# A change to a kernel

A Trainium2 kernel in Tile for eight cores. Each change is traced through the code before it is run; then its result is given, and at the end why.

## The inputs

From the reference program:

~~~python
kernel_name = 'mk_sandwich_d1_jaxref_r8_baf5f8'
~~~

The reference program's inputs, by name, type and shape, before any split over the cores:

~~~text
L0_attn_x: bfloat16 [4, 1024, 128]
L0_attn_w_qkv: bfloat16 [384, 128]
L0_attn_w_out: bfloat16 [128, 128]
L0_attn_sorf_signs: bfloat16 [16, 4, 3, 64]
L0_attn_sorf_scales: bfloat16 [16, 4, 64]
L0_ffn_gate_w: bfloat16 [8, 128]
L0_ffn_gate_b: bfloat16 [8]
L0_ffn_w1: bfloat16 [8, 128, 512]
L0_ffn_b1: bfloat16 [8, 512]
L0_ffn_w2: bfloat16 [8, 512, 128]
L0_ffn_b2: bfloat16 [8, 128]
~~~

## The kernel

This version passes the check below.

~~~python
import numpy as np
import ml_dtypes
import concourse.bass as bass
import concourse.tile as tile
from concourse import mybir
from concourse.libnrt import (
    PhysicalAddress,
    get_dma_mask_from_physical,
    logical_to_physical_core_id,
)
F32 = mybir.dt.float32
BF16 = mybir.dt.bfloat16
ACT = mybir.ActivationFunctionType
OP = mybir.AluOpType
AX = mybir.AxisListType
POOL = mybir.EngineType.Pool
NT = 512
NJ = 4
NH = 16
HD = 8
NM = 32
NE = 8
def input_shard_spec():
    return {"L0_attn_x": (("core_a", "core_b"), "hbm", None)}
def _hadamard(n):
    h = np.array([[1.0]])
    while h.shape[0] < n:
        h = np.block([[h, h], [h, -h]])
    return h
def _consts():
    packs = []
    for group in (_const_a(), _const_b()):
        cols, parts, off = {}, [], 0
        for name, arr in group:
            full = np.zeros((128, arr.shape[1]), np.float32)
            full[: arr.shape[0]] = arr
            cols[name] = (off, arr.shape[1], arr.shape[0])
            off += arr.shape[1]
            parts.append(full)
        packs.append((cols, np.concatenate(parts, axis=1).astype(ml_dtypes.bfloat16)))
    return packs
def _const_a():
    return [("ident", np.eye(128)), ("center", np.eye(128) - 1.0 / 128)]
def _const_b():
    h64 = _hadamard(64)
    e16 = np.zeros((NH, 128))
    e16[np.arange(128) // HD, np.arange(128)] = 1.0
    hmask = np.zeros((128, NH))
    hmask[np.arange(128), np.arange(128) // HD] = 1.0
    smask = np.zeros((128, 4, 9))
    for p in range(128):
        smask[p, p // NM, :] = 1.0
    return [
        ("e16", e16),
        ("h64", h64),
        ("h8rep", np.tile(h64[:, :HD], (1, NH))),
        ("hmask", hmask),
        ("hmaskS", hmask / 4096.0),
        ("smask", np.tile(smask.reshape(128, 36), (1, 4))),
    ]
def _rope():
    freqs = 10000.0 ** (-np.arange(0, HD, 2, dtype=np.float64) / HD)
    out = np.zeros((2, 128, 2, NT), np.float32)
    j, p = np.meshgrid(np.arange(NJ), np.arange(128), indexing="ij")
    sign = np.where(np.arange(128) % 2 == 0, -1.0, 1.0)[:, None]
    for half in range(2):
        pos = np.maximum(half * NT + 4 * p.ravel() + j.ravel() - 1, 0)
        d = np.arange(128) % HD
        ang = freqs[d // 2][:, None] * pos[None, :]
        out[half, :, 0] = np.cos(ang)
        out[half, :, 1] = sign * np.sin(ang)
    return out.reshape(2, 128, 2 * NT).astype(ml_dtypes.bfloat16)
def _route(arm, rank):
    base = arm.logical - arm.logical % 8
    src = arm.pa.phys
    dst = logical_to_physical_core_id(base + rank, arm.node_id_4, trn_type="TRN2")
    pa = PhysicalAddress.from_phys(dst)
    return pa.pnc, pa.rid, get_dma_mask_from_physical(src, dst)
STAGES = (
    [(e, 0, 2) for e in range(8)]
    + [(e, 2, 2) for e in range(6)]
    + [(6, 2, 1), (6, 3, 1), (7, 2, 1), (7, 3, 1)]
)
def kernel(tc, ins, outs):
    nc = tc.nc
    x_d = ins["L0_attn_x"]
    out_d = outs[0]
    (colsA, packA), (colsB, packB) = _consts()
    packA_d = nc.inline_tensor(packA, name="cpacka")
    packB_d = nc.inline_tensor(packB, name="cpackb")
    rope_d = nc.inline_tensor(_rope(), name="ropetab")
    zrow_d = nc.inline_tensor(np.zeros((1, NE * 512), ml_dtypes.bfloat16), name="zrow")
    with (
        tc.sbuf_pool(name="w", bufs=1) as wp,
        tc.sbuf_pool(name="s", bufs=1) as sp,
        tc.sbuf_pool(name="h", bufs=8) as hp,
        tc.psum_pool(name="ps", bufs=8) as pp,
        tc.manual_schedule(
            engines={POOL, mybir.EngineType.PE, mybir.EngineType.Activation, mybir.EngineType.DVE}
        ),
    ):
        def sb(shape, dt, name):
            return sp.tile(shape, dt, name=name)
        def ps(shape, dt=F32, name="b"):
            return pp.tile(shape, dt, name=name, tag="b")
        srx = wp.tile([128, 2, 144], BF16, name="srx")
        gbuf = [wp.tile([128, 8, 256], BF16, name=f"gbuf{h}") for h in range(2)]
        with tc.collective(
            replica_groups=[list(range(8))], shared_outs=[srx[:], gbuf[0][:], gbuf[1][:]], sems=4
        ) as cc:
            wkv = wp.tile([128, 2, 128], BF16, name="wkv")
            nc.scalar.dma_start(
                out=wkv[:], in_=ins["L0_attn_w_qkv"][128:384, :].rearrange("(t o) e -> o t e", t=2)
            )
            cstA = wp.tile([128, packA.shape[1]], BF16, name="cstA")
            nc.sync.dma_start(out=cstA[:], in_=packA_d[:, :])
            x_sb = wp.tile([128, NJ, 128], BF16, name="x_sb")
            nc.sync.dma_start(
                out=x_sb[:],
                in_=x_d.rearrange("c l e -> (c l) e").rearrange("(p j) e -> p j e", j=NJ),
            )
            cstB = wp.tile([128, packB.shape[1]], BF16, name="cstB")
            nc.scalar.dma_start(out=cstB[:], in_=packB_d[:, :])
            sg = wp.tile([NH, 192], BF16, name="sg")
            nc.scalar.dma_start(
                out=sg[:],
                in_=ins["L0_attn_sorf_signs"][:, 0, :, :].rearrange("h k p -> h (k p)"),
            )
            gx = wp.tile([128, NM], BF16, name="gx")
            nc.gpsimd.dma_start(
                out=gx[:],
                in_=ins["L0_attn_sorf_scales"][:, 0:1, 0:NM].broadcast_to([NH, HD, NM]),
            )
            s1b = wp.tile([128, 1], BF16, name="s1b")
            nc.gpsimd.dma_start(
                out=s1b[:], in_=ins["L0_attn_sorf_signs"][:, 0, 0:1, 0:HD].rearrange("h o d -> h d o")
            )
            wq = wp.tile([128, 128], BF16, name="wq")
            nc.sync.dma_start(out=wq[:], in_=ins["L0_attn_w_qkv"][0:128, :])
            half = nc.sync.partition_id() % 2
            rope = wp.tile([128, 2, NT], BF16, name="rope")
            nc.sync.dma_start(
                out=rope[:].rearrange("p a t -> p (a t)"),
                in_=rope_d[bass.ds(half, 1), :, :].rearrange("o p t -> (o p) t"),
            )
            wo = wp.tile([128, 128], BF16, name="wo")
            nc.sync.dma_start(out=wo[:], in_=ins["L0_attn_w_out"][:, :])
            gw = wp.tile([NE, 128], BF16, name="gw")
            nc.sync.dma_start(out=gw[:], in_=ins["L0_ffn_gate_w"][:, :])
            gbc = wp.tile([NE, 1], BF16, name="gbc")
            nc.sync.dma_start(out=gbc[:], in_=ins["L0_ffn_gate_b"].rearrange("(e o) -> e o", o=1))
            b2r = wp.tile([NE, 128], BF16, name="b2r")
            nc.sync.dma_start(out=b2r[:], in_=ins["L0_ffn_b2"][:, :])
            wl = wp.tile([128, NE, 512], BF16, name="wl")
            w1 = [wp.tile([128, 2, 512], BF16, name=f"w1_{i}") for i in range(4)]
            w2 = [wp.tile([128, 2, 4, 128], BF16, name=f"w2_{i}") for i in range(4)]
            for i in range(4):
                e2 = slice(2 * i, 2 * i + 2)
                nc.sync.dma_start(
                    out=w1[i][0:127], in_=ins["L0_ffn_w1"][e2, 0:127, :].rearrange("e d h -> d e h")
                )
                nc.sync.dma_start(out=w1[i][127:128], in_=ins["L0_ffn_b1"][e2, :].unsqueeze(0))
                if i == 0:
                    nc.sync.dma_start(
                        out=wl[127:128], in_=zrow_d[:, :].rearrange("o (e h) -> o e h", e=NE)
                    )
                if i % 2 == 0:
                    e4 = slice(2 * i, 2 * i + 4)
                    nc.sync.dma_start(
                        out=wl[0:127, e4, :],
                        in_=ins["L0_ffn_w1"][e4, 127:128, :].rearrange("e o h -> o e h").broadcast_to([127, 4, 512]),
                    )
            def fold(e, engine):
                w = w1[e // 2][:, e % 2, :]
                engine.tensor_tensor(w, w, wl[:, e, :], op=OP.subtract)
            def C(name):
                tile_, cols = (cstA, colsA) if name in colsA else (cstB, colsB)
                o, n, r = cols[name]
                return tile_[0:r, o : o + n]
            ident = C("ident")
            zero = sb([128, NT], BF16, "zero")
            nc.vector.memset(zero[:], 0.0)
            def spin(n):
                pz = ps([128, NT])
                for _ in range(n):
                    nc.tensor.matmul(pz[:], lhsT=zero[:, 0:128], rhs=zero[:], start=True, stop=True)
            spin(6)
            warm = sb([128, 1], F32, "warm")
            nc.vector.memset(warm[:], 0.0)
            nc.scalar.activation(warm[:], warm[:], ACT.Exp)
            mhalf = sb([128, NJ], F32, "mhalf")
            nc.gpsimd.memset(mhalf[:], -0.5)
            identf = sb([128, 128], F32, "identf")
            nc.gpsimd.tensor_copy(identf[:], ident)
            def rstd(var, n, name):
                ve = sb([128, n], F32, name + "_ve")
                nc.vector.tensor_scalar(ve[:], var, 1e-5, None, op0=OP.add)
                r = sb([128, n], F32, name)
                nc.gpsimd.tensor_tensor(r[:], ve[:], mhalf[:, 0:n], op=OP.pow)
                return r
            pt = ps([128, 2, 128], BF16)
            for t in range(2):
                nc.tensor.transpose(pt[:, t, :], wkv[:, t, :], ident)
            wT = sb([128, 2, 128], BF16, "wT")
            nc.scalar.copy(wT[:], pt[:])
            px = ps([128, NJ, 128], BF16)
            for j in range(NJ):
                nc.tensor.transpose(px[:, j, :], x_sb[:, j, :], ident)
            def swapped(out, w):
                wp_ = w.rearrange("p (i two) -> p i two", two=2)
                op_ = out.rearrange("p (i two) -> p i two", two=2)
                for two in range(2):
                    nc.tensor.matmul(
                        op_[:, :, two], lhsT=C("center"), rhs=wp_[:, :, 1 - two], start=True, stop=True
                    )
            pc = ps([128, 256])
            nc.tensor.matmul(
                pc[:], lhsT=C("center"), rhs=wT[:].rearrange("p t o -> p (t o)"), start=True, stop=True
            )
            psw = ps([128, 128])
            swapped(psw[:], wT[:, 0, :])
            st = sb([128, NJ, 6], F32, "st")
            mv = sb([128, NJ, 2], F32, "mv")
            xT = sb([128, NJ, 128], BF16, "xT")
            for j in range(NJ):
                nc.vector.bn_stats(st[:, j, :], x_sb[:, j, :])
            nc.vector.tensor_copy(xT[:], px[:])
            for j in range(NJ):
                nc.vector.bn_aggr(mv[:, j, :], st[:, j, :])
            wch = sb([128, 256], BF16, "wch")
            nc.scalar.copy(wch[:], pc[:])
            wsw = sb([128, 128], BF16, "wsw")
            nc.scalar.copy(wsw[:], psw[:])
            xTf = xT[:].rearrange("p j t -> p (j t)")
            vxe = sb([128, NJ], F32, "vxe")
            nc.vector.tensor_scalar(vxe[:], mv[:, :, 1], 1e-5, None, op0=OP.add)
            gs = sb([128, NM], BF16, "gs")
            nc.gpsimd.tensor_tensor(gs[:], gx[:], s1b[:].broadcast_to([128, NM]), op=OP.mult)
            gm = sb([128, NH, NM], BF16, "gm")
            nc.gpsimd.tensor_tensor(
                gm[:],
                C("hmaskS").unsqueeze(2).broadcast_to([128, NH, NM]),
                gs[:].unsqueeze(1).broadcast_to([128, NH, NM]),
                op=OP.mult,
            )
            r1 = sb([128, NJ], F32, "r1")
            nc.gpsimd.tensor_tensor(r1[:], vxe[:], mhalf[:], op=OP.pow)
            dg = sb([128, NJ, 128], BF16, "dg")
            nc.gpsimd.tensor_tensor(
                dg[:],
                ident.unsqueeze(1).broadcast_to([128, NJ, 128]),
                r1[:].unsqueeze(2).broadcast_to([128, NJ, 128]),
                op=OP.mult,
            )
            psg = ps([64, 2, 128])
            for t in range(2):
                nc.tensor.matmul(
                    psg[:, t, :], lhsT=sg[:, 64 * (t + 1) : 64 * (t + 2)], rhs=C("e16"), start=True, stop=True
                )
            a1 = sb([64, 128], BF16, "a1")
            nc.vector.tensor_tensor(a1[:], psg[:, 0, :], C("h8rep"), op=OP.mult)
            s3x = sb([64, 128], F32, "s3x")
            nc.scalar.copy(s3x[:], psg[:, 1, :])
            def rotate(out, src, h):
                c = slice(256 * h, 256 * h + 256)
                nc.vector.tensor_tensor(out[:], src[:], rope[:, :, c], op=OP.mult)
            pb = ps([64, 128])
            nc.tensor.matmul(pb[:], lhsT=C("h64"), rhs=a1[:], start=True, stop=True)
            wcl = sb([128, 256], BF16, "wcl")
            nc.vector.tensor_tensor(wcl[:], pc[:], wch[:], op=OP.subtract)
            a2 = sb([64, 128], BF16, "a2")
            nc.vector.tensor_tensor(a2[:], pb[:], s3x[:], op=OP.mult)
            pk_ = [ps([128, 2, 256]) for _ in range(2)]
            kt = [sb([128, 2, 256], BF16, f"kt{h}") for h in range(2)]
            for h in range(2):
                c = slice(256 * h, 256 * h + 256)
                nc.tensor.matmul(pk_[h][:, 0, :], lhsT=wch[:, 0:128], rhs=xTf[:, c], start=True, stop=True)
                nc.tensor.matmul(pk_[h][:, 1, :], lhsT=wsw[:], rhs=xTf[:, c], start=True, stop=True)
            ptq = ps([128, 128], BF16)
            nc.tensor.transpose(ptq[:], wq[:], ident)
            wqT = sb([128, 128], BF16, "wqT")
            nc.scalar.copy(wqT[:], ptq[:])
            pcm = ps([128, NH, NM])
            nc.tensor.matmul(
                pcm[:], lhsT=a2[:], rhs=C("h64")[:, 0:NM].unsqueeze(1).broadcast_to([64, NH, NM]), start=True, stop=True
            )
            rotate(kt[0], pk_[0], 0)
            wbd = sb([128, NH, NM], BF16, "wbd")
            nc.vector.tensor_tensor(wbd[:], pcm[:], gm[:], op=OP.mult)
            wbdf = wbd[:].rearrange("p h m -> p (h m)")
            pkv = [ps([128, 2, 256]), None]
            ksq = sb([128, NJ, 128], F32, "ksq")
            for jj in range(2):
                for n, ww in enumerate((wch, wcl)):
                    for i in range(2):
                        nc.tensor.matmul(
                            pkv[jj][:, i, :], lhsT=xT[:, 2 * jj + i, :], rhs=ww[:],
                            start=(n == 0 and i == 0), stop=(n == 1 and i == 1),
                        )
                if jj == 0:
                    pkv[1] = ps([128, 2, 256])
                    pqw = ps([128, 2, 128])
                    nc.tensor.matmul(pqw[:, 0, :], lhsT=C("center"), rhs=wqT[:], start=True, stop=True)
                    swapped(pqw[:, 1, :], wqT[:])
                for i in range(2):
                    j = 2 * jj + i
                    nc.scalar.activation(
                        ksq[:, j, :], pkv[jj][:, i, 0:128], ACT.Square, scale=r1[:, j : j + 1]
                    )
            wqh = sb([128, 2, 128], BF16, "wqh")
            xc = sb([128, NJ, 128], F32, "xc")
            nc.gpsimd.tensor_tensor(
                xc[:], x_sb[:], mv[:, :, 0:1].broadcast_to([128, NJ, 128]), op=OP.subtract
            )
            kphi = sb([128, NJ, NT], BF16, "kphi")
            nraw = sb([128, NJ, NH], F32, "nraw")
            enk = sb([128, NJ, NH], F32, "enk")
            wv = sb([128, NJ, NH], F32, "wv")
            vext = sb([128, NJ, NH, 9], F32, "vext")
            vhi = sb([128, NJ, 144], BF16, "vhi")
            vlo = sb([128, NJ, 144], BF16, "vlo")
            vf = vext[:].rearrange("p j h c -> p j (h c)")
            def norm_sum(jj):
                sl = slice(2 * jj, 2 * jj + 2)
                nc.vector.tensor_reduce(
                    nraw[:, sl, :],
                    ksq[:, sl, :].rearrange("p j (h d) -> p j h d", d=HD),
                    axis=AX.X,
                    op=OP.add,
                )
            def norm_exp(jj):
                sl = slice(2 * jj, 2 * jj + 2)
                nc.scalar.activation(enk[:, sl, :], nraw[:, sl, :], ACT.Exp, scale=-0.5)
                nc.gpsimd.tensor_copy(vext[:, sl, :, 8], enk[:, sl, :])
            def value_half(jj):
                sl = slice(2 * jj, 2 * jj + 2)
                nc.vector.tensor_tensor(
                    wv[:, sl, :], enk[:, sl, :], r1[:, sl].unsqueeze(2).broadcast_to([128, 2, NH]), op=OP.mult
                )
                nc.vector.tensor_tensor(
                    vext[:, sl, :, 0:8],
                    pkv[jj][:, :, 128:256].rearrange("p j (h d) -> p j h d", d=HD),
                    wv[:, sl, :].unsqueeze(3).broadcast_to([128, 2, NH, HD]),
                    op=OP.mult,
                )
                nc.gpsimd.tensor_copy(vhi[:, sl, :], vf[:, sl, :])
            def value_lo(jj):
                sl = slice(2 * jj, 2 * jj + 2)
                nc.vector.tensor_tensor(vlo[:, sl, :], vf[:, sl, :], vhi[:, sl, :], op=OP.subtract)
            def kfeat(j):
                pk = ps([128, NT])
                c = slice(128 * (j % 2), 128 * (j % 2) + 128)
                for n in range(2):
                    nc.tensor.matmul(
                        pk[:], lhsT=kt[j // 2][:, n, c], rhs=wbdf, start=(n == 0), stop=(n == 1)
                    )
                nc.scalar.activation(kphi[:, j, :], pk[:], ACT.Exp, scale=r1[:, j : j + 1])
            kfeat(0)
            rotate(kt[1], pk_[1], 1)
            norm_sum(0)
            norm_sum(1)
            nc.vector.tensor_copy(wqh[:], pqw[:])
            norm_exp(0)
            norm_exp(1)
            kfeat(1)
            pxn = ps([128, NJ, 128])
            for j in range(NJ):
                nc.tensor.matmul(pxn[:, j, :], lhsT=x_sb[:, j, :], rhs=dg[:, j, :], start=True, stop=True)
            value_half(0)
            kfeat(2)
            value_half(1)
            value_lo(0)
            value_lo(1)
            xnT = sb([128, NT], BF16, "xnT")
            def xn_copy(h):
                nc.scalar.copy(
                    xnT[:, 256 * h : 256 * h + 256], pxn[:, 2 * h : 2 * h + 2, :].rearrange("p j t -> p (j t)")
                )
            xn_copy(0)
            kfeat(3)
            xn_copy(1)
            pwo = ps([128, 128], BF16)
            nc.tensor.transpose(pwo[:], wo[:], ident)
            woT = sb([128, 128], F32, "woT")
            pq, qt, qsq = [], [], []
            def q_rows(h):
                pq.append(ps([128, 2, 256]))
                qt.append(sb([128, 2, 256], BF16, f"qt{h}"))
                qsq.append(sb([128, 256], BF16, f"qsq{h}"))
                for n in range(2):
                    nc.tensor.matmul(
                        pq[h][:, n, :], lhsT=wqh[:, n, :], rhs=xnT[:, 256 * h : 256 * h + 256], start=True, stop=True
                    )
            q_rows(0)
            rotate(qt[0], pq[0], 0)
            pS = ps([128, 4, 36])
            def smat(j):
                for hb in range(4):
                    for n, vv in enumerate((vhi, vlo)):
                        nc.tensor.matmul(
                            pS[:, hb, :],
                            lhsT=kphi[:, j, hb * 128 : (hb + 1) * 128],
                            rhs=vv[:, j, hb * 36 : (hb + 1) * 36],
                            start=(j == 0 and hb == 0 and n == 0),
                            stop=(j == NJ - 1 and hb == 3 and n == 1),
                        )
            for j in range(NJ):
                smat(j)
            q_rows(1)
            sme = sb([128, 2, 144], BF16, "sme")
            sloc = sb([128, 144], F32, "sloc")
            pSf = pS[:].rearrange("p a b -> p (a b)")
            nc.vector.tensor_tensor(sme[:, 0, :], pSf, C("smask"), op=OP.mult)
            nc.vector.tensor_tensor(sloc[:], pSf, C("smask"), op=OP.mult)
            nc.vector.tensor_tensor(sme[:, 1, :], sloc[:], sme[:, 0, :], op=OP.subtract)
            for e in range(2):
                fold(e, nc.gpsimd)
            for arm in tc.SwitchCoreId([POOL], n=128):
                pid_, rid_, mask_ = _route(arm, (arm.logical % 8) ^ 1)
                cc.remote_dma(
                    srx[:], sme[:], remote_sem=cc.sems[0], pid=pid_, routing_id=rid_, dma_engine_mask=mask_
                )
                cc.wait_inc(cc.sems[0], bin(mask_).count("1"), acquire=[srx[:]])
            H = range(2)
            qphi = sb([128, 4, NT], BF16, "qphi")
            po = [None, None]
            def qfeat(h, g):
                c = slice(256 * h, 256 * h + 256)
                pk = ps([128, 2, 256])
                for q in range(2):
                    hb = 2 * g + q
                    for n in range(2):
                        nc.tensor.matmul(
                            pk[:, q, :], lhsT=wbdf[:, hb * 128 : (hb + 1) * 128], rhs=qt[h][:, n, :],
                            start=(q == 0 and n == 0), stop=(q == 1 and n == 1),
                        )
                nc.scalar.activation(qphi[:, 2 * g : 2 * g + 2, c], pk[:], ACT.Exp)
            def omat(h, src, first):
                for hb in range(4):
                    for i in range(2):
                        j = 2 * h + i
                        for n in range(2):
                            nc.tensor.matmul(
                                po[h][:, i, hb * 4 : hb * 4 + 4, :],
                                lhsT=qphi[:, hb, j * 128 : (j + 1) * 128],
                                rhs=src[:, n, hb * 36 : (hb + 1) * 36],
                                start=(first and n == 0 and i == 0 and hb == 0),
                                stop=(not first and n == 1 and i == 1 and hb == 3),
                            )
            gwf = sb([NE, 128], F32, "gwf")
            nc.gpsimd.tensor_tensor(
                gwf[:], gw[:], gw[:, 127:128].broadcast_to([NE, 128]), op=OP.subtract
            )
            nc.gpsimd.tensor_copy(gwf[:, 127:128], gbc[:])
            eq = sb([128, NJ, NH], F32, "eq")
            def qnorm_mm(h):
                pn[h] = ps([128, 2, NH])
                for i in range(2):
                    nc.tensor.matmul(
                        pn[h][:, i, :], lhsT=qsq[h][:, i * 128 : (i + 1) * 128], rhs=C("hmask"), start=True, stop=True
                    )
            def qnorm(h):
                nc.vector.tensor_scalar(
                    eq[:, 2 * h : 2 * h + 2, :], pn[h][:], 174.0, 2.0 * float(np.log(32e-6)), op0=OP.min, op1=OP.add
                )
                nc.scalar.activation(eq[:, 2 * h : 2 * h + 2, :], eq[:, 2 * h : 2 * h + 2, :], ACT.Exp, scale=0.5)
            def w2_load(ii):
                for i in ii:
                    nc.scalar.dma_start(
                        out=w2[i][:],
                        in_=ins["L0_ffn_w2"][2 * i : 2 * i + 2].rearrange("e (p b) o -> p e b o", b=4),
                    )
            pn = [None, None]
            rotate(qt[1], pq[1], 1)
            nc.scalar.activation(qsq[0][:], pq[0][:, 0, :], ACT.Square)
            qfeat(0, 0)
            qfeat(0, 1)
            qnorm_mm(0)
            qnorm(0)
            nc.scalar.activation(qsq[1][:], pq[1][:, 0, :], ACT.Square)
            qfeat(1, 0)
            po[0] = ps([128, 2, NH, 9])
            omat(0, sme, True)
            omat(0, srx, False)
            nc.scalar.copy(woT[:], pwo[:])
            w2_load((0, 1))
            qfeat(1, 1)
            qnorm_mm(1)
            spin(3)
            fold(4, nc.vector)
            nhi = sb([128, NT], BF16, "nhi")
            x1 = [sb([128, 2, 128], F32, f"x1_{h}") for h in H]
            x1c = [sb([128, 2, 128], F32, f"x1c_{h}") for h in H]
            gate = [sb([128, 2, NE], F32, f"gate{h}") for h in H]
            acc = [sb([128, 2, 128], F32, f"acc{h}") for h in H]
            nlo = [sb([128, 256], BF16, f"nlo{h}") for h in H]
            n1 = [sb([128, 2, 128], F32, f"n1_{h}") for h in H]
            for h in H:
                nc.gpsimd.memset(n1[h][:, :, 127:128], 1.0)
            for e in range(2, 4):
                fold(e, nc.gpsimd)
            osb = [sb([128, 2, 128], F32, f"osb{h}") for h in H]
            rec = [sb([128, 2, NH], F32, f"rec{h}") for h in H]
            oT = [sb([128, 2, 128], F32, f"oT{h}") for h in H]
            lg = [sb([128, 2, NE], F32, f"lg{h}") for h in H]
            ex = [sb([128, 2, NE], F32, f"ex{h}") for h in H]
            zs = [sb([128, 2], F32, f"zs{h}") for h in H]
            pnt, pat, pot, plg = {}, {}, {}, {}
            m2, ra, m3, r3 = {}, {}, {}, {}
            def stats(src, name):
                s_ = sb([128, 2, 6], F32, name + "_s")
                m_ = sb([128, 2, 2], F32, name + "_m")
                for i in range(2):
                    nc.vector.bn_stats(s_[:, i, :], src[:, i, :])
                for i in range(2):
                    nc.vector.bn_aggr(m_[:, i, :], s_[:, i, :])
                return m_
            def heads_a(h):
                nc.vector.tensor_tensor(
                    rec[h][:], po[h][:, :, :, 8], eq[:, 2 * h : 2 * h + 2, :], op=OP.max
                )
            def heads_b(h):
                nc.vector.reciprocal(rec[h][:], rec[h][:])
            def heads_o(h):
                nc.vector.tensor_tensor(
                    osb[h][:].rearrange("p j (h d) -> p j h d", d=HD),
                    po[h][:, :, :, 0:8],
                    rec[h][:].unsqueeze(3).broadcast_to([128, 2, NH, HD]),
                    op=OP.mult,
                )
            def heads_t(h):
                pot[h] = ps([128, 2, 128])
                for i in range(2):
                    nc.tensor.transpose(pot[h][:, i, :], osb[h][:, i, :], identf[:])
            def heads_c(h):
                nc.scalar.copy(oT[h][:], pot[h][:])
            def project_out(h):
                pat[h] = ps([128, 2, 128])
                for i in range(2):
                    nc.tensor.matmul(pat[h][:, i, :], lhsT=oT[h][:, i, :], rhs=woT[:], start=True, stop=True)
            def attn_copy(h):
                at = sb([128, 2, 128], F32, f"at{h}")
                nc.vector.tensor_copy(at[:], pat[h][:])
                pat[h] = at
            mr = [sb([128, 2], F32, f"mr{h}") for h in H]
            cov = [sb([128, 2], F32, f"cov{h}") for h in H]
            uv = [sb([128, 2], F32, f"uv{h}") for h in H]
            ln1s = [sb([128, 2, 6], F32, f"ln1s{h}") for h in H]
            ccj = sb([128, 2, 128], F32, "ccj")
            def ln1_bn(h, i):
                nc.vector.bn_stats(ln1s[h][:, i, :], pat[h][:, i, :])
            lnv = {}
            def ln1(h):
                m2[h] = sb([128, 2, 2], F32, f"m2_{h}")
                for i in range(2):
                    nc.vector.bn_aggr(m2[h][:, i, :], ln1s[h][:, i, :])
                ve = lnv[h] = sb([128, 2], F32, f"ve{h}")
                nc.vector.tensor_scalar(ve[:], m2[h][:, :, 1], 1e-5, None, op0=OP.add)
                ra[h] = sb([128, 2], F32, f"ra{h}")
                nc.gpsimd.tensor_tensor(ra[h][:], ve[:], mhalf[:, 0:2], op=OP.pow)
                if h == 0:
                    heads_a(1)
            def ln1_cov(h):
                ve = lnv[h]
                nc.vector.reciprocal(uv[h][:], ve[:])
                nc.vector.tensor_tensor_reduce(
                    out=ccj[:, 0, :], in0=pat[h][:, 0, :], in1=xc[:, 2 * h, :], scale=1.0 / 64, scalar=0.0,
                    op0=OP.mult, op1=OP.add, accum_out=cov[h][:, 0:1],
                )
                nc.vector.tensor_tensor(uv[h][:], uv[h][:], m2[h][:, :, 1], op=OP.mult)
                nc.vector.tensor_tensor_reduce(
                    out=ccj[:, 1, :], in0=pat[h][:, 1, :], in1=xc[:, 2 * h + 1, :], scale=1.0 / 64, scalar=0.0,
                    op0=OP.mult, op1=OP.add, accum_out=cov[h][:, 1:2],
                )
                nc.vector.tensor_tensor(uv[h][:], uv[h][:], vxe[:, 2 * h : 2 * h + 2], op=OP.add)
                if h == 0:
                    heads_b(1)
            def ln2_w(h):
                w = sb([128, 2], F32, f"w{h}")
                for i in range(2):
                    nc.vector.scalar_tensor_tensor(
                        w[:, i : i + 1], cov[h][:, i : i + 1], ra[h][:, i : i + 1], uv[h][:, i : i + 1],
                        op0=OP.mult, op1=OP.add,
                    )
                r3[h] = sb([128, 2], F32, f"r3{h}")
                nc.gpsimd.tensor_tensor(r3[h][:], w[:], mhalf[:, 0:2], op=OP.pow)
            def ln2_x(h, i):
                nc.vector.scalar_tensor_tensor(
                    x1[h][:, i, :], pat[h][:, i, :], ra[h][:, i : i + 1], xc[:, 2 * h + i, :],
                    op0=OP.mult, op1=OP.add,
                )
            def ln2_m(h):
                nc.vector.tensor_tensor(mr[h][:], m2[h][:, :, 0], ra[h][:], op=OP.mult)
            def normed(h):
                for i in range(2):
                    nc.vector.tensor_scalar(
                        n1[h][:, i, 0:127], x1[h][:, i, 0:127], mr[h][:, i : i + 1], r3[h][:, i : i + 1],
                        op0=OP.subtract, op1=OP.mult,
                    )
            def normed_t(h):
                pnt[h] = ps([128, 256])
                for i in range(2):
                    nc.tensor.transpose(pnt[h][:, i * 128 : (i + 1) * 128], n1[h][:, i, :], identf[:])
            def nhi_copy(h):
                nc.scalar.copy(nhi[:, 256 * h : 256 * h + 256], pnt[h][:])
            def residual(h):
                sl = slice(2 * h, 2 * h + 2)
                dm = sb([128, 2], F32, f"dm{h}")
                nc.gpsimd.tensor_tensor(dm[:], mv[:, sl, 0], mr[h][:], op=OP.subtract)
                nc.gpsimd.tensor_tensor(
                    x1c[h][:], x1[h][:], dm[:].unsqueeze(2).broadcast_to([128, 2, 128]), op=OP.add
                )
            def nlo_sub(h):
                nc.vector.tensor_tensor(nlo[h][:], pnt[h][:], nhi[:, 256 * h : 256 * h + 256], op=OP.subtract)
            def logits(h):
                plg[h] = ps([128, 2, 2, NE])
                for i in range(2):
                    c = slice(i * 128, (i + 1) * 128)
                    for n, src in enumerate((nhi[:, 256 * h : 256 * h + 256], nlo[h])):
                        nc.tensor.matmul(
                            plg[h][:, i], lhsT=src[:, c], rhs=gwT[:],
                            start=(i == 0 and n == 0), stop=(i == 1 and n == 1),
                        )
            def top2(h):
                nc.vector.tensor_copy(lg[h][:], plg[h][:, :, 0, :])
                nc.vector.tensor_tensor(lg[h][:], lg[h][:], plg[h][:, :, 1, :], op=OP.add)
                mx = sb([128, 2, 8], F32, f"mx{h}")
                for i in range(2):
                    nc.vector.max(mx[:, i, :], lg[h][:, i, :])
                nc.vector.tensor_tensor(
                    ex[h][:], lg[h][:], mx[:, :, 0:1].broadcast_to([128, 2, NE]), op=OP.subtract
                )
                nc.vector.tensor_tensor(
                    gate[h][:], lg[h][:], mx[:, :, 1:2].broadcast_to([128, 2, NE]), op=OP.is_ge
                )
            def gate_exp(h):
                nc.scalar.activation(ex[h][:], ex[h][:], ACT.Exp)
            def gates(h):
                nc.vector.tensor_reduce(zs[h][:], ex[h][:], axis=AX.X, op=OP.add)
                nc.vector.tensor_tensor(gate[h][:], gate[h][:], ex[h][:], op=OP.mult)
                nc.vector.reciprocal(zs[h][:], zs[h][:])
                nc.vector.tensor_tensor(
                    gate[h][:], gate[h][:], zs[h][:].unsqueeze(2).broadcast_to([128, 2, NE]), op=OP.mult
                )
                nc.vector.tensor_copy(gb16[h][:], gate[h][:])
            pgt, gT, py0 = {}, {}, {}
            gb16 = [sb([128, 2, NE], BF16, f"gateb{h}") for h in H]
            def bias_a(h):
                pgt[h] = ps([NE, 2, 128], BF16)
                for i in range(2):
                    nc.tensor.transpose(pgt[h][:, i, :], gb16[h][:, i, :], ident)
                gT[h] = sb([NE, 2, 128], BF16, f"gT{h}")
                nc.vector.tensor_copy(gT[h][:], pgt[h][:])
            def bias_mm(h):
                py0[h] = ps([128, 2, 128])
                for i in range(2):
                    nc.tensor.matmul(py0[h][:, i, :], lhsT=gT[h][:, i, :], rhs=b2r[:], start=True, stop=True)
            def bias_add(h, dst):
                nc.vector.tensor_tensor(dst[:], dst[:], py0[h][:], op=OP.add)
            def l1_mm(e, j0, nj):
                w1v = w1[e // 2][:, e % 2, :].rearrange("d (p b) -> d b p", b=4)
                n = nj * 128
                per = NT // n
                phs = []
                for g in range(4 // per):
                    ph = ps([128, per, n])
                    for q in range(per):
                        nc.tensor.matmul(
                            ph[:, q, :], lhsT=w1v[:, g * per + q, :], rhs=nhi[:, j0 * 128 : j0 * 128 + n],
                            start=True, stop=True,
                        )
                    phs.append(ph)
                return phs
            def l1_ht(e, j0, nj):
                return hp.tile([128, 4, nj * 128], BF16, name="ht", tag=f"ht{nj}", bufs=4)
            def l1_ev(e, nj, phs, ht, g, engine):
                per = NT // (nj * 128)
                dst = ht[:, g * per : (g + 1) * per, :]
                if engine is nc.scalar:
                    nc.scalar.activation(dst, phs[g][:], ACT.Relu)
                else:
                    nc.vector.tensor_scalar(dst, phs[g][:], 0.0, None, op0=OP.max)
            def layer2(e, j0, nj, ht):
                py = ps([128, nj, 128])
                for i in range(nj):
                    for b in range(4):
                        nc.tensor.matmul(
                            py[:, i, :],
                            lhsT=ht[:, b, i * 128 : (i + 1) * 128],
                            rhs=w2[e // 2][:, e % 2, b, :],
                            start=(b == 0),
                            stop=(b == 3),
                        )
                return py
            def combine(e, j0, nj, py, shared):
                h, k = j0 // 2, j0 % 2
                if shared or e == 0:
                    dst = acc[h] if e == 0 else hp.tile([128, 2, 128], F32, name="tmp", tag="tmp", bufs=3)
                    nc.vector.tensor_tensor(
                        dst[:], py[:], gate[h][:, :, e : e + 1].broadcast_to([128, 2, 128]), op=OP.mult
                    )
                    if h in py0 and e:
                        bias_add(h, dst)
                        del py0[h]
                    if e:
                        nc.gpsimd.tensor_tensor(acc[h][:], acc[h][:], dst[:], op=OP.add)
                    return
                for i in range(nj):
                    nc.vector.scalar_tensor_tensor(
                        acc[h][:, k + i, :], py[:, i, :], gate[h][:, k + i, e : e + 1], acc[h][:, k + i, :],
                        op0=OP.mult, op1=OP.add,
                    )
            ov = out_d.rearrange("c l e -> (c l) e").rearrange("(r p j) e -> p r j e", r=8, j=NJ)
            m4, r4 = {}, {}
            xo = [sb([128, 2, 128], BF16, f"xo{h}") for h in H]
            def stats_row(h, i, filler=None):
                s_ = sb([128, 6], F32, f"ln3s{h}{i}")
                m_ = sb([128, 2], F32, f"ln3m{h}{i}")
                nc.vector.bn_stats(s_[:], acc[h][:, i, :])
                nc.vector.bn_aggr(m_[:], s_[:])
                ve = sb([128, 1], F32, f"ln3v{h}{i}")
                nc.vector.tensor_scalar(ve[:], m_[:, 1:2], 1e-5, None, op0=OP.add)
                r_ = sb([128, 1], F32, f"ln3r{h}{i}")
                nc.gpsimd.tensor_tensor(r_[:], ve[:], mhalf[:, 0:1], op=OP.pow)
                if filler is not None:
                    filler()
                nc.vector.tensor_scalar(acc[h][:, i, :], acc[h][:, i, :], m_[:, 0:1], None, op0=OP.subtract)
                return r_
            def norm_row(h, i, r_):
                nc.vector.scalar_tensor_tensor(
                    xo[h][:, i, :], acc[h][:, i, :], r_[:], x1c[h][:, i, :], op0=OP.mult, op1=OP.add
                )
            def final_stats(h):
                m4[h] = stats(acc[h], f"ln3_{h}")
                r4[h] = rstd(m4[h][:, :, 1], 2, f"r4{h}")
            def final_norm(h):
                engine = nc.gpsimd
                engine.tensor_tensor(
                    acc[h][:], acc[h][:], m4[h][:, :, 0:1].broadcast_to([128, 2, 128]), op=OP.subtract
                )
                engine.tensor_tensor(
                    acc[h][:], acc[h][:], r4[h][:].unsqueeze(2).broadcast_to([128, 2, 128]), op=OP.mult
                )
                engine.tensor_tensor(xo[h][:], acc[h][:], x1c[h][:], op=OP.add)
            def final_send(h, js, sem, last):
                c = slice(128 * js[0], 128 * js[-1] + 128)
                for arm in tc.SwitchCoreId([POOL, mybir.EngineType.SP], n=128):
                    me = arm.logical % 8
                    pid_, rid_, mask_ = _route(arm, 0)
                    cc.remote_dma(
                        gbuf[h][:, me, c],
                        xo[h][:].rearrange("p j e -> p (j e)")[:, c],
                        remote_sem=cc.sems[sem],
                        pid=pid_,
                        routing_id=rid_,
                        dma_engine_mask=mask_,
                    )
                    if me == 0 and last:
                        tot = 0
                        base = arm.logical - me
                        d0 = arm.pa.phys
                        for r in range(8):
                            s = logical_to_physical_core_id(base + r, arm.node_id_4, trn_type="TRN2")
                            tot += bin(get_dma_mask_from_physical(s, d0)).count("1")
                        for k in last:
                            cc.wait_inc(cc.sems[k], tot, acquire=[gbuf[h][:]])
                        nc.sync.dma_start(
                            out=ov[:, :, 2 * h : 2 * h + 2, :],
                            in_=gbuf[h][:].rearrange("p r (j e) -> p r j e", e=128),
                        )
            N = len(STAGES)
            hts, phs = [None] * N, [None] * N
            def first(s):
                if phs[s] is None:
                    phs[s] = l1_mm(*STAGES[s])
                    hts[s] = l1_ht(*STAGES[s])
            def evac(s, engines):
                for g, engine in enumerate(engines):
                    l1_ev(STAGES[s][0], STAGES[s][2], phs[s], hts[s], g, engine)
            A, V = nc.scalar, nc.vector
            def out_matrix(h, part):
                if part == 0:
                    po[h] = ps([128, 2, NH, 9])
                omat(h, sme if part == 0 else srx, part == 0)
            heads_a(0)
            heads_b(0)
            heads_o(0)
            qnorm(1)
            w2_load((2,))
            for e in range(5, NE):
                fold(e, nc.vector)
            heads_t(0)
            heads_c(0)
            w2_load((3,))
            out_matrix(1, 0)
            project_out(0)
            out_matrix(1, 1)
            pgw = ps([128, NE])
            nc.tensor.transpose(pgw[:], gwf[:], identf[0:NE, 0:NE])
            gwT = sb([128, 2, NE], BF16, "gwT")
            nc.scalar.copy(gwT[:, 0, :], pgw[:])
            spin(8)
            for i in range(2):
                ln1_bn(0, i)
            ln1(0)
            ln1_cov(0)
            ln2_w(0)
            heads_o(1)
            ln2_x(0, 0)
            ln2_x(0, 1)
            ln2_m(0)
            nc.vector.tensor_tensor(gwT[:, 1, :], pgw[:], gwT[:, 0, :], op=OP.subtract)
            normed(0)
            heads_t(1)
            heads_c(1)
            normed_t(0)
            nhi_copy(0)
            project_out(1)
            first(0)
            evac(0, (A, A))
            nlo_sub(0)
            attn_copy(1)
            first(1)
            evac(1, (A, A))
            logits(0)
            first(2)
            ln1_bn(1, 0)
            ln1_bn(1, 1)
            ln1(1)
            top2(0)
            gate_exp(0)
            evac(2, (A, A))
            ln1_cov(1)
            gates(0)
            ahead = 2
            for s in range(N):
                py = layer2(*STAGES[s], hts[s])
                new = list(range(ahead + 1, min(s + 4 if s < 11 else 2 * s - 6, N)))
                for t in new:
                    first(t)
                ahead = max([ahead] + new)
                if s == 10:
                    bias_a(1)
                combine(*STAGES[s], py, s < 8)
                for t in new:
                    if t >= N - 4:
                        evac(t, (A,))
                    else:
                        evac(t, (A, V if t in (5, 7, 9) else A))
                if s == 0:
                    ln2_w(1)
                    ln2_x(1, 0)
                    ln2_x(1, 1)
                    ln2_m(1)
                    residual(0)
                if s == 1:
                    normed(1)
                if s == 3:
                    normed_t(1)
                    nhi_copy(1)
                    residual(1)
                    bias_a(0)
                if s == 4:
                    nlo_sub(1)
                    bias_mm(0)
                if s == 5:
                    logits(1)
                    top2(1)
                if s == 6:
                    gate_exp(1)
                    gates(1)
                if s == 9:
                    final_stats(0)
                    final_norm(0)
                if s == 11:
                    bias_mm(1)
                    bias_add(1, acc[1])
                    final_send(0, (0, 1), 1, (1,))
                if s == N - 2:
                    ra2 = stats_row(1, 0)
            rb2 = stats_row(1, 1, lambda: norm_row(1, 0, ra2))
            final_send(1, (0,), 2, ())
            norm_row(1, 1, rb2)
            final_send(1, (1,), 3, (2, 3))
~~~

## The check

Each version is built for the chip and then run in the instruction-level simulator with its race detector on. The run must end, and the outputs must be finite and agree with the reference within bounds. A version can fail by a data race, a semaphore race, a deadlock, NaN or inf, wrong values, a read of memory that it has not written, or a refusal by the build. The simulator fills memory that was never written with NaN and refuses most reads of bytes that still belong to an earlier tile. Tile gives a tile its slot at its first write; tiles of one tag take their slots in the order in which the code first writes them, while other ready work may be reordered; a deadlock over slots is found when the kernel is built.

## Change 1, to the kernel above

~~~diff
--- before.py
+++ after.py
@@ -557,7 +557,7 @@
                 ve = lnv[h] = sb([128, 2], F32, f"ve{h}")
                 nc.vector.tensor_scalar(ve[:], m2[h][:, :, 1], 1e-5, None, op0=OP.add)
                 ra[h] = sb([128, 2], F32, f"ra{h}")
-                nc.gpsimd.tensor_tensor(ra[h][:], ve[:], mhalf[:, 0:2], op=OP.pow)
+                nc.gpsimd.tensor_scalar(ra[h][:], m2[h][:, :, 1], 1e-5, -0.5, op0=OP.add, op1=OP.pow)
                 if h == 0:
                     heads_a(1)
             def ln1_cov(h):
~~~

### Trace

1. The diff has one hunk, in `ln1(h)`. The Pool instruction `tensor_tensor(ra[h][:], ve[:], mhalf[:, 0:2], op=OP.pow)` becomes `tensor_scalar(ra[h][:], m2[h][:, :, 1], 1e-5, -0.5, op0=OP.add, op1=OP.pow)`. The output is still `ra[h]`, [128, 2] F32. The input moves from `ve` to the strided variance column of `m2[h]`, [128, 2, 2] F32 in SBUF. `mhalf` is no longer read here. No semaphore, tag or PSUM tile is named.

2. Who writes `m2[h][:, :, 1]`? `m2[h] = sb([128, 2, 2], F32, ...)` is followed by `for i in range(2): nc.vector.bn_aggr(m2[h][:, i, :], ln1s[h][:, i, :])`. For i=0 elements 0 and 1 are written, for i=1 elements 2 and 3. The new read takes elements 1 and 3, both written. `ln1s[h]` is filled by `ln1_bn(0, 0)` and `ln1_bn(0, 1)` before `ln1(0)`, and by `ln1_bn(1, 0)` and `ln1_bn(1, 1)` before `ln1(1)`. No unwritten byte is read.

3. Is the Pool read ordered after the DVE write? The tiles are tracked, and semaphores are generated from tile access history, with manual schedule fixing only the engine order. Before, Pool waited for the DVE `tensor_scalar` writing `ve`; now it waits for the second `bn_aggr`, one DVE instruction earlier. Both are cross-engine RAW edges of the same kind. The existing `residual` reads `mv[:, sl, 0]` on Pool, a column written by `bn_aggr`, so that cross-engine form is already used.

4. Does a later write hit `m2[h]` while Pool reads? `m2[h]` has a unique name in pool `sp` with bufs=1. Later uses are `uv[h] * m2[h][:, :, 1]` in `ln1_cov` and `m2[h][:, :, 0] * ra[h]` in `ln2_m`, both reads. No WAR exists, and tile slots are unchanged.

5. Is `ve` still used? `lnv[h]` holds it, and `ln1_cov` reads it in `nc.vector.reciprocal(uv[h][:], ve[:])`. Its producer remains. `mhalf` is still read by `rstd`, `r1`, `ln2_w` and `stats_row`. Nothing is orphaned.

6. Are the operands legal on Pool? The input and output are both SBUF; Pool's ban concerns PSUM only, and `pat[h]`, which is PSUM for h=0, is not touched. Immediates are fp32, output F32, starts are multiples of 4. Input shape is [128, 2] with step 2 elements, i.e. 8 bytes, at the threshold of the slower Pool read and a matter of speed only. `tensor_scalar` with two immediates and two ops is used on DVE in `qnorm` with `op0=OP.min, op1=OP.add`. On Pool, this kernel prints no `tensor_scalar`; the question is whether `pow` as op1 with an immediate is accepted. Pool already evaluates `OP.pow` in `tensor_tensor`, and the Trainium skill does not state a bar on `tensor_scalar` for Pool. That leaves a small residual doubt about the build.

7. Values: old `ra = (var + 1e-5) ^ (-0.5)`, with the sum rounded to F32 in `ve`. New: op0 gives var + 1e-5, op1 raises to -0.5. The operand order is (in op0 s1) op1 s2, as `qnorm` and `normed` (`subtract` then `mult`) rely on, so the base is the variance sum and the exponent is -0.5, not reversed. Variance is non-negative, base at least about 1e-5, hence finite. With fp32 internals, at most a last-bit difference arises. Could that flip a top-2 choice? `ra` scales x1, which feeds logits; a relative difference near 1e-7 is far below the bf16 roundings elsewhere. `uv` uses `ve` separately, mismatching `ra` by at most an ulp; harmless.

8. Deadlock: for h=0, the Pool queue position is the same; it depends on an earlier DVE instruction than before. Consumers `ln2_w` and `ln2_x` on DVE come after `bn_aggr`. With an edge pointing further back, no cycle can form. For h=1 the order is `attn_copy(1)`, `ln1_bn`, `ln1(1)`, then the same chain. `heads_a(1)` after `ln1(0)` touches `rec[1]` only.

9. Same-engine neighbours on Pool: before `ln1(0)` stand fold 2 and 3, writing `w1[1]`, unrelated. After it, `ln2_w`'s pow reads `w` and `mhalf`, whose `memset` is far earlier. The following reader of `ra[h]` is DVE, served by the same RAW edge as before.

10. Weighing: the riskiest new access is the Pool read of `m2[h][:, :, 1]`, closed by the two `bn_aggr` writes under Tile's tracking. The only open doubt is whether the build takes `add` then `pow` in a Pool `tensor_scalar`. The forecast is that it passes.

Verdict before the run: it passes the check (chance of passing: 87 in 100).

### Result

The version was refused by the build.

~~~text
AssertionError: tensor_scalar on nc.gpsimd: op0=add and op1=pow must each be one of bypass, add, subtract, mult, max, min, is_equal, is_gt, is_ge, is_le, is_lt, the Pool engine's TENSOR_SCALAR op set (neuron-cc: NCC_IXCG966 "Instruction engine check failed (Pool)"; a bit-vector op pair is a Vector-engine-only form there, NCC_IBIR766). not_equal and the bit-vector ops run on nc.vector.tensor_scalar; divide, pow, mod and abs_max on neither engine's tensor_scalar
~~~

## Trying a fix

The message refuses a `tensor_scalar` on `nc.gpsimd` with op0=add and op1=pow. Of the two, add is in the printed Pool set and pow is not. The only such instruction is the one that change 1 put into `ln1(h)`; steps 6 and 10 left its acceptance open. Pool's existing pow instructions are all `tensor_tensor` with `mhalf`, a form the passing kernel builds, and every other printed `tensor_scalar` runs on `nc.vector` without pow. A repair has to supply the exponent as a tensor while Pool still takes the variance straight from `m2[h]`. Pool can add 1e-5 into `ra[h]` and then raise that tile in place against `mhalf[:, 0:2]`. Pointing the pow back at `ve` would undo the change, and moving it to the Vector engine is barred by the same message.

~~~diff
--- before.py
+++ after.py
@@ -558,5 +558,6 @@
                 nc.vector.tensor_scalar(ve[:], m2[h][:, :, 1], 1e-5, None, op0=OP.add)
                 ra[h] = sb([128, 2], F32, f"ra{h}")
-                nc.gpsimd.tensor_scalar(ra[h][:], m2[h][:, :, 1], 1e-5, -0.5, op0=OP.add, op1=OP.pow)
+                nc.gpsimd.tensor_scalar(ra[h][:], m2[h][:, :, 1], 1e-5, None, op0=OP.add)
+                nc.gpsimd.tensor_tensor(ra[h][:], ra[h][:], mhalf[:, 0:2], op=OP.pow)
                 if h == 0:
                     heads_a(1)
~~~

The Pool `tensor_scalar` now carries only add, which the message lists, and pow returns to the `tensor_tensor` form already built. The sum is rounded to F32 as `ve` was, so the values should match the original. No tile or space is added. The new in-place read and write of `ra[h]` stays on the same partitions, and Tile tracks that dependency, as with `acc[h]` in `combine`. The residual risk is a refusal of the single-op Pool form, which looks small. Chance of passing: 94 in 100.

The patched version passed the check.

The run confirms that Pool's `tensor_scalar` takes a lone add and that the in-place pow passes; it was not run on a chip. The patch cures the refusal: Pool still reads the variance from `m2[h]` without waiting for `ve`. It gives up the single fused instruction, so Pool executes two with a dependency between them. The printed code shows no other place with the slip.

## Why change 1 failed

An ALU op is legal for an engine and an instruction together, not for an engine alone. The build's message is the source of the rule, and it names `pow` as outside `tensor_scalar` on the Vector engine as well. Before the change the lines were protected by their split: a DVE `tensor_scalar` did the addition, and a Pool `tensor_tensor` took the power with the exponent in a tile. Data, ordering and slots play no part.

On a chip. The build refuses this version, so no program exists and nothing reaches a chip.

The trace in hindsight. Step 6 went wrong. It asked the right question, whether `pow` is accepted as `op1` of a Pool `tensor_scalar`, then leaned on "Pool already evaluates `OP.pow` in `tensor_tensor`". An operation allowed in one instruction was assumed allowed in another on the same engine, and step 10 kept that as the only open doubt at a high chance of passing. The code gave a hint: each reciprocal square root, in `rstd`, `r1`, `ln1`, `ln2_w` and `stats_row`, first adds 1e-5 with a DVE `tensor_scalar` or takes a ready sum, and then calls `tensor_tensor` with `mhalf`, a tile made only to hold -0.5. No `tensor_scalar` in the kernel before the change uses `pow`. That detour suggests the direct form is barred, though it does not prove it. The patched version keeps the detour for the power and does the addition for `ra[h]` on Pool, while the Vector engine still computes the same sum in `ve` for `ln1_cov`.

Step 8 says that `heads_a(1)` touches `rec[1]` only; it writes only `rec[1]`, but it also reads `po[1]` and `eq`. This does not bear on the result.

To carry over. When a change moves an ALU op such as `pow` into another instruction or onto another engine, check it against the op set of that instruction on that engine; the engine's use of the op in another instruction shows nothing. On Pool, `tensor_scalar` takes bypass, add, subtract, mult, max, min and the five listed comparisons only.
